# A change to a kernel

A Trainium2 kernel in raw Bass. Each change is traced through the code before it is run; then its result is given, and at the end why.

## The inputs

From the reference program:

~~~python
kernel_name = 'mk_flamingo_gated_d1_seqx_r2_6e1307'
~~~

The reference program's inputs, by name, type and shape:

~~~text
x: float32 [4, 1024, 2048]
ctx_4096: float32 [4, 64, 2048]
g_xattn: float32 [1]
g_ffn: float32 [1]
L0_xattn_Wq: float32 [2048, 2048]
L0_xattn_bq: float32 [2048]
L0_xattn_Wk: float32 [2048, 2048]
L0_xattn_bk: float32 [2048]
L0_ffn_Wq: float32 [64, 2048]
L0_ffn_Wr: float32 [48, 64]
L0_ffn_aux_keys: float32 [512, 64]
L0_ffn_aux_values: float32 [512, 2048]
L0_ffn_Wvd: float32 [128, 2048]
L0_ffn_Wvu: float32 [2048, 128]
L0_ffn_Wu1: float32 [512, 2048]
L0_ffn_bu1: float32 [512]
L0_ffn_Wu2: float32 [1, 512]
L0_ffn_bu2: float32 [1]
L0_ffn_gate_w1: float32 []
L0_ffn_gate_bias: float32 []
L0_ffn_log_rel: float32 [512]
~~~

## The kernel

This version passes the check below. Parts that the changes do not touch are left out, as marked.

~~~python
from contextlib import ExitStack
import concourse.bass as bass
from concourse import mybir
P = 128
D = 2048
KC = D // P
BATCH, SEQ, NCTX = 4, 1024, 64
TILES = BATCH * SEQ // P
PAIRS = TILES // 2
CR = BATCH * NCTX
HU = 512
BOT, RDIM, NSLOT, VB, TOPK = 64, 48, 512, 128, 8
QN = 512
# ... lines 14 to 16 left out
QC = 2 * NCTX
BW = QC + BOT + UA
CWN = NCTX + BOT + HU
# ... lines 20 to 31 left out
def f32(ap):
    return ap.bitcast(F32)
# ... lines 34 to 38 left out
def at(t, i):
    return t[:, bass.ds(i, 1), :].rearrange("p o n -> p (o n)")
class Memory:
    def __init__(self, nc, ctx, tag):
        self.nc, self.ctx, self.tag = nc, ctx, tag
    def sb(self, name, shape, dt=F32):
        return self.ctx.enter_context(self.nc.sbuf_tensor(f"{self.tag}_{name}", shape, dt))
    def ps(self, name, shape=(P, QN), dt=F32):
        return self.ctx.enter_context(self.nc.psum_tensor(f"{self.tag}_{name}", list(shape), dt))
    def sem(self, name):
        return self.ctx.enter_context(self.nc.semaphore(f"{self.tag}_{name}"))
def transpose_group(pe, bank, src, g, ident, rows=P):
    for k in range(4):
        c = 4 * g + k
        ins = pe.transpose(bank[:, k * rows:(k + 1) * rows], src[0:rows, c * P:(c + 1) * P],
                           ident[0:rows, 0:rows])
    return ins
def keys_block(nc, io, scr, keep):
    with ExitStack() as ctx:
        m = Memory(nc, ctx, "ky")
# ... lines 59 to 61 left out
        raw = m.sb("bias_rows", [2 * KC, P])
# ... lines 63 to 77 left out
        turned, hi_done, lo_done = m.sem("turned"), m.sem("hi_done"), m.sem("lo_done")
        product, biased, key_hi, key_lo = m.sem("product"), m.sem("biased"), m.sem("key_hi"), m.sem("key_lo")
        dot_done, row_done = m.sem("dot_done"), m.sem("row_done")
        block = ctx.enter_context(nc.Block())
        wk = io["Wk"].rearrange("(t p) d -> t p d", p=P)
        C = 2 * GROUPS
        def load(sp, n, u):
            sp.dma_start(rows[u][:], wk[bass.ds(n, 1)].rearrange("o p d -> p (o d)")).then_inc(rows_in[u], 16)
        @block.sync
        def _(sp):
            for g in range(GROUPS):
                sp.dma_start(crow[0][:, g * QN:(g + 1) * QN],
                             io["ctx"][0:P, g * QN:(g + 1) * QN]).then_inc(quarter_in[g], 16)
            sp.dma_start(crow[1][:], io["ctx"][P:2 * P, :]).then_inc(rest_in, 16)
            load(sp, 0, 0)
            sp.dma_start(raw[0:KC, :], io["bk"].rearrange("(c p) -> c p", p=P)).then_inc(small_in, 16)
            sp.dma_start(raw[KC:2 * KC, :], io["bq"].rearrange("(c p) -> c p", p=P)).then_inc(small_in, 16)
# ... lines 95 to 98 left out
            sp.dma_start(scr["ctx"], io["ctx"]).then_inc(keep["ctx_stored"], 16)
            with sp.Fori(1, KC // 2) as j:
                for u in range(2):
                    sp.wait_ge(turned, C + GROUPS * (2 * j + u - 1))
                    load(sp, 2 * j + u, u)
            for u in range(2):
                sp.wait_ge(turned, C + GROUPS * (KC + u - 1))
# ... lines 106 to 114 left out
        def _(pe):
            pe.wait_ge(ident_done, 2)
            for n in range(C):
# ... lines 118 to 120 left out
                transpose_group(pe, bank[n % GROUPS], crow[n // GROUPS], n % GROUPS, ident).then_inc(turned, 1)
            for g in range(GROUPS):
# ... lines 123 to 125 left out
                transpose_group(pe, bank[g], rows[0], g, ident).then_inc(turned, 1)
            pe.wait_ge(small_in, 16 * 7)
            pe.transpose(ps_bias[:, 0:2 * KC], raw[:], ident[0:2 * KC, 0:2 * KC]).then_inc(bias_turned, 1)
            def body(j, first=False, last=False):
                for u in range(2):
# ... lines 131 to 133 left out
                    for g in range(GROUPS):
                        pe.wait_ge(lo_done, C + GROUPS * n + g + 1)
                        for c in range(4 * g, 4 * g + 4):
                            ins = split_product(pe, kp[u][:, 0:CR], (T[u][0][:, c, :], T[u][1][:, c, :]),
                                                (ctxT[0][:, c, :], ctxT[1][:, c, :]), c == 0, c == KC - 1)
                        if g == GROUPS - 1:
                            ins.then_inc(product, 1)
# ... lines 141 to 144 left out
                        transpose_group(pe, bank[g], rows[1 - u], g, ident).then_inc(turned, 1)
            body(0, first=True)
            pe.wait_ge(diag_done, 2)
            for r in range(2):
                ins = pe.matmul(ps_mu[:, r * P:(r + 1) * P], ones[:], diag[r][:], start=True, stop=True)
            ins.then_inc(mu_ready, 1)
# ... lines 151 to 159 left out
        def _(act):
            def parts_hi(n, u):
                for g in range(GROUPS):
                    act.wait_ge(turned, C + GROUPS * n + g + 1)
                    act.activation(T[u][0][:, 4 * g:4 * g + 4, :],
                                   bank[g][:].rearrange("p (k n) -> p k n", k=4),
                                   ACT.Copy).then_inc(hi_done, 1)
            def key_parts(n, u):
                act.wait_ge(biased, n + 1)
                act.activation(KT[0][:, bass.ds(n, 1), :].rearrange("p o n -> p (o n)"), kf[u][:],
                               ACT.Copy).then_inc(key_hi, 1)
            def body(j, last=False):
                for u in range(2):
# ... lines 173 to 175 left out
                    if last and u == 0:
                        act.wait_ge(next_in[0], 16)
                        act.activation(T[0][0][:].rearrange("p c x -> p (c x)"), rows[0][:],
                                       ACT.Copy).then_inc(next_hi, 1)
            for n in range(C):
                act.wait_ge(turned, n + 1)
                act.activation(ctx_part(n, 0), bank[n % GROUPS][:].rearrange("p (k n) -> p k n", k=4),
                               ACT.Copy).then_inc(hi_done, 1)
# ... lines 184 to 191 left out
        def _(dve):
            def parts_lo(n, u):
                for g in range(GROUPS):
                    dve.wait_ge(hi_done, C + GROUPS * n + g + 1)
                    dve.tensor_tensor(T[u][1][:, 4 * g:4 * g + 4, :],
                                      bank[g][:].rearrange("p (k n) -> p k n", k=4),
                                      f32(T[u][0][:, 4 * g:4 * g + 4, :]), ALU.subtract).then_inc(lo_done, 1)
            def key_parts(n, u):
                dve.wait_ge(product, n + 1)
                dve.tensor_scalar(kf[u][:], kp[u][:, 0:CR], bias[:, bass.ds(n, 1)], None,
                                  ALU.add).then_inc(biased, 1)
                dve.drain()
                dve.scalar_tensor_tensor(dot[:], kf[u][:], bias[:, bass.ds(KC + n, 1)], dot[:],
                                         ALU.mult, ALU.add).then_inc(dot_done, 1)
                dve.wait_ge(key_hi, n + 1)
                hi = f32(KT[0][:, bass.ds(n, 1), :]).rearrange("p o n -> p (o n)")
                dve.tensor_tensor(KT[1][:, bass.ds(n, 1), :].rearrange("p o n -> p (o n)"), kf[u][:], hi,
                                  ALU.subtract).then_inc(key_lo, 1)
            def body(j, last=False):
                for u in range(2):
# ... lines 212 to 214 left out
                    if last and u == 0:
                        dve.wait_ge(next_hi, 1)
                        dve.tensor_tensor(T[0][1][:].rearrange("p c x -> p (c x)"), rows[0][:],
                                          f32(T[0][0][:]).rearrange("p c x -> p (c x)"),
                                          ALU.subtract).then_inc(next_lo, 1)
            dve.memset(dot[:], 0.0)
            for n in range(C):
                dve.wait_ge(hi_done, n + 1)
                dve.tensor_tensor(ctx_part(n, 1), bank[n % GROUPS][:].rearrange("p (k n) -> p k n", k=4),
                                  f32(ctx_part(n, 0)), ALU.subtract).then_inc(lo_done, 1)
# ... lines 225 to 227 left out
            for r in range(2):
                for k in range(4):
                    dve.bn_stats(stats[r][:, k, :], crow[r][:, k * QN:(k + 1) * QN])
                dve.drain()
                dve.bn_aggr(mv[r][:], stats[r][:])
                dve.drain()
# ... lines 234 to 246 left out
def load_wq(sp, io, rows, sems, n, u):
    wq = io["Wq"].rearrange("(c p) (t x) -> t p c x", p=P, x=P)
    sp.dma_start(rows[u][:].rearrange("p (c x) -> p c x", x=P),
                 wq[bass.ds(n, 1)].rearrange("o p c x -> p (o c) x")).then_inc(sems[u], 16)
def score_weights_block(nc, io, scr, keep):
    with ExitStack() as ctx:
        m = Memory(nc, ctx, "sw")
# ... lines 254 to 263 left out
        block = ctx.enter_context(nc.Block())
        def half(t, h):
            return t[:, h * KC // 2:(h + 1) * KC // 2, :]
        @block.sync
        def _(sp):
            def store(n, u):
                sp.wait_ge(out_lo, n + 1)
                for part in range(2):
                    sp.dma_start(scr["mt"][part, :, bass.ds(n, 1), :].rearrange("p o n -> p (o n)"),
# ... lines 273 to 292 left out
        def _(pool):
            mean = keep["mu_all"][:].unsqueeze(1).broadcast_to([P, KC, CR])
            pool.tensor_tensor(cent[:], f32(ctxT[0][:]), mean, ALU.subtract).then_inc(shifted, 1)
            pool.wait_ge(shifted, 1)
            pool.tensor_tensor(cent[:], cent[:], f32(ctxT[1][:]), ALU.add).then_inc(summed, 1)
            for h in range(2):
                pool.wait_ge(cent_lo, h + 1)
                for part in range(2):
                    pool.dma_start(half(scr["cent"][part], h), f32(half(ctxT[part], h))).then_inc(keep["cent_out"], 16)
        @block.scalar
        def _(act):
            def weights_hi(n, u):
                act.wait_ge(rows_in[u], 8 * (n - u) + 16)
                for h in range(2):
                    act.activation(half(T[u][0], h), half(wq_rows[u], h), ACT.Copy).then_inc(hi_done, 1)
            def step(n, u, j, first=False, ahead=True):
# ... lines 309 to 313 left out
                act.activation(out[u][0], mp[u][:, 0:CR], ACT.Copy).then_inc(out_hi, 1)
# ... lines 315 to 320 left out
            for u in range(2):
                step(4 + u, u, 2)
                act.activation(half(ctxT[0], u), half(cent, u), ACT.Copy).then_inc(cent_hi, 1)
# ... lines 324 to 329 left out
        def _(dve):
            def weights_lo(n, u):
                for h in range(2):
                    dve.wait_ge(hi_done, 2 * (n - 1) + h + 1)
                    dve.tensor_tensor(half(T[u][1], h), half(wq_rows[u], h), f32(half(T[u][0], h)),
                                      ALU.subtract).then_inc(lo_done, 1)
            def step(n, u, ahead=True):
# ... lines 337 to 339 left out
                dve.tensor_tensor(out[u][1], mp[u][:, 0:CR], f32(out[u][0]), ALU.subtract).then_inc(out_lo, 1)
# ... lines 341 to 343 left out
            for u in range(2):
                step(4 + u, u)
                dve.wait_ge(cent_hi, u + 1)
                dve.tensor_tensor(half(ctxT[1], u), half(cent, u), f32(half(ctxT[0], u)),
                                  ALU.subtract).then_inc(cent_lo, 1)
# ... lines 349 to 354 left out
        def _(pe):
            def body(j, first=False):
                for u in range(2):
# ... lines 358 to 360 left out
                    for c in range(KC):
                        if c % (KC // 2) == 0 and not (first and u == 0):
                            pe.wait_ge(lo_done, 2 * (n - 1) + c // (KC // 2) + 1)
                        ins = split_product(pe, mp[u][:, 0:CR], (T[u][0][:, c, :], T[u][1][:, c, :]),
                                            (KT[0][:, c, :], KT[1][:, c, :]), c == 0, c == KC - 1)
                    ins.then_inc(product, 1)
# ... lines 367 to 383 left out
def ffn_block(nc, io, scr, keep):
    with ExitStack() as ctx:
        m = Memory(nc, ctx, "fw")
# ... lines 387 to 403 left out
        turned, hi_done, lo_done = m.sem("turned"), m.sem("hi_done"), m.sem("lo_done")
# ... lines 405 to 411 left out
        block = ctx.enter_context(nc.Block())
# ... lines 413 to 420 left out
        def _(sp):
            sp.dma_start(wr[:], io["Wr"]).then_inc(small_in, 16)
            sp.dma_start(ak[:], io["aux_keys"].rearrange("(t p) b -> p t b", p=P)).then_inc(small_in, 16)
            for half in range(2):
                sp.dma_start(logr[BOT:BOT + 2, half * NSLOT:(half + 1) * NSLOT],
                             io["log_rel"].rearrange("(a n) -> a n", a=1).broadcast_to([2, NSLOT])
                             ).then_inc(small_in, 16)
            for n in range(FFN_RING, len(jobs)):
                sp.wait_ge(turned, GROUPS * (n - FFN_RING + 1))
# ... lines 430 to 434 left out
            sp.dma_start(scr["wvu"], wvuT.rearrange("p c n -> p (c n)")).then_inc(wvu_stored, 16)
            for u in (1, 0):
                last = max(n for n in range(len(jobs)) if ffn_buffer(n) == u)
                sp.wait_ge(turned, GROUPS * (last + 1))
# ... lines 439 to 441 left out
        def _(pe):
            def turn_values(k):
# ... lines 444 to 446 left out
                for t in range(2):
                    ins = pe.transpose(ps_rk[:, t * P:(t + 1) * P], avT[:, t * P:(t + 1) * P], ident[:])
                ins.then_inc(av_turned, 1)
            for n, (r, _) in enumerate(jobs):
                pe.wait_ge(rows_in[ffn_buffer(n)], 16 * (n // FFN_RING + 1))
                for g in range(GROUPS):
                    if n:
                        pe.wait_ge(lo_done, GROUPS * (n - 1) + g + 1)
                    transpose_group(pe, bank[g], rows[ffn_buffer(n)], g, ident, r).then_inc(turned, 1)
                if n in PRODUCTS:
                    pe.wait_ge(lo_done, GROUPS * n)
                    for c in range(KC):
                        ins = split_product(pe, ps_av[:, 0:2 * P], (wvd[0][:, c, :], wvd[1][:, c, :]),
                                            (part[0][:, c, :], part[1][:, c, :]), c == 0, c == KC - 1)
                    ins.then_inc(product, 1)
                if n - 1 in PRODUCTS:
                    turn_values(PRODUCTS.index(n - 1))
                if n == 2:
                    pe.wait_ge(small_in, 16 * 4)
                    for t in range(4):
                        ins = pe.transpose(ps_small[0:BOT, t * P:(t + 1) * P], ak[:, t, :], ident[:])
                    ins.then_inc(keys_turned, 1)
# ... lines 469 to 473 left out
                if n == 4:
# ... lines 475 to 478 left out
                    for t in range(4):
                        ins = pe.transpose(ps_small[:, t * P:(t + 1) * P], ak2[:, t, :], ident[:])
                    ins.then_inc(keys_turned, 1)
# ... lines 482 to 484 left out
        def _(act):
            for n, (r, dst) in enumerate(jobs):
# ... lines 487 to 492 left out
                for g in range(GROUPS):
                    act.wait_ge(turned, GROUPS * n + g + 1)
                    act.activation(dst[0][:, 4 * g:4 * g + 4, :],
                                   bank[g][:, 0:4 * r].rearrange("p (k n) -> p k n", k=4),
                                   ACT.Copy).then_inc(hi_done, 1)
                if n == 2:
                    act.wait_ge(small_in, 16 * 4)
                    act.activation(wr2[:, 0:BOT], wr[:], ACT.Copy)
                    act.activation(wr2[:, BOT:2 * BOT], wr[:], ACT.Copy).then_inc(wr2_done, 1)
                    act.activation(ak2[:, :, 0:BOT], ak[:], ACT.Copy, scale=0.125)
                    act.activation(ak2[:, :, BOT:2 * BOT], ak[:], ACT.Copy, scale=0.125).then_inc(ak2_done, 1)
                if n == 7:
                    act.wait_ge(slot_f32, 2)
                    act.activation(rs1[:, 0:NSLOT], gate2, ACT.Copy)
                    act.activation(rs1[:, NSLOT:2 * NSLOT], akT8, ACT.Copy)
                    act.activation(rs2[BOT:BOT + 2, :], logr[BOT:BOT + 2, :], ACT.Copy).then_inc(slot_hi, 1)
        @block.vector
        def _(dve):
            dve.memset(q2s[BOT:BOT + 2, :].bitcast(F32), 1.0)
            for n, (r, dst) in enumerate(jobs):
                for g in range(GROUPS):
                    turned_group = bank[g][:, 0:4 * r].rearrange("p (k n) -> p k n", k=4)
                    if n == WVU:
                        dve.wait_ge(turned, GROUPS * n + g + 1)
                        dve.tensor_copy(wvuT[:, 4 * g:4 * g + 4, :], turned_group).then_inc(lo_done, 1)
                    else:
                        dve.wait_ge(hi_done, high_parts(n) + g + 1)
                        dve.tensor_tensor(dst[1][:, 4 * g:4 * g + 4, :], turned_group,
                                          f32(dst[0][:, 4 * g:4 * g + 4, :]), ALU.subtract).then_inc(lo_done, 1)
# ... lines 522 to 535 left out
                    dve.wait_ge(rk_ready, 1)
                    dve.tensor_copy(rkT[0:RDIM, :], ps_rk[0:RDIM, :]).then_inc(rk_out, 1)
                if n == 4:
                    dve.wait_ge(g_ready, 1)
                    dve.tensor_scalar(gate2, ps_g[:], 1.0 / float(RDIM) ** 0.5, None, ALU.mult).then_inc(slot_f32, 1)
                    dve.wait_ge(keys_turned, 2)
                    dve.tensor_copy(akT8, ps_small[:]).then_inc(slot_f32, 1)
                if n == 7:
                    dve.wait_ge(slot_hi, 1)
                    dve.tensor_tensor(rs2[0:BOT, 0:NSLOT], gate2[0:BOT, :], f32(rs1[0:BOT, 0:NSLOT]), ALU.subtract)
                    dve.tensor_tensor(rs2[0:BOT, NSLOT:2 * NSLOT], akT8[0:BOT, :],
                                      f32(rs1[0:BOT, NSLOT:2 * NSLOT]), ALU.subtract)
                    dve.tensor_tensor(rs2[BOT:BOT + 1, :], logr[BOT:BOT + 1, :], f32(rs2[BOT:BOT + 1, :]),
                                      ALU.subtract)
            dve.wait_ge(late_in, 32)
            dve.tensor_scalar(keep["wu2"][:], keep["wu2"][:], 0.5, None, ALU.mult)
def load_x(sp, io, rows, sems, t, u):
    sp.dma_start(rows[u][:], io["x"].rearrange("(t p) d -> t p d", p=P)[bass.ds(t, 1)].rearrange("o p d -> p (o d)")
                 ).then_inc(sems[u], 16)
def join_batch_b(sp, scr, done, part, k):
    sp.dma_start(scr["b"][part, :, :, :, k, :],
                 scr[("mt", "cent")[k]][part].rearrange("p c (b n) -> p c b n", n=NCTX)).then_inc(done, 16)
def load_joined_b(sp, scr, keep, b):
    for part in range(2):
        sp.dma_start(f32(keep["bw"][part][:, :, 0:2 * NCTX]),
# ... lines 561 to 577 stand in the diff
            sp.dma_start(f32(keep["bw"][part][:, :, k * NCTX:(k + 1) * NCTX]),
                         scr[name][part, :, :, bass.ds(b * NCTX, NCTX)]).then_inc(keep["b_in"], 16)
def token_block(nc, io, scr, keep):
    with ExitStack() as ctx:
        m = Memory(nc, ctx, "tk")
        ident = keep["ident"]
# ... lines 584 to 590 stand in the diff
        rstd1 = [m.sb(f"rstd1_{u}", [P, 1]) for u in range(2)]
        nscale = m.sb("neg_score_scale", [P, 1])
        neg_max = m.sb("neg_max", [P, 1])
        esum, einv = m.sb("exp_sum", [P, 1]), m.sb("exp_inv", [P, 1])
        hid, act1, hw, picked = (keep["rows"][2][:, k * HU:(k + 1) * HU] for k in range(4))
        ws, wT = (keep["rows"][3][:, k * NSLOT:(k + 1) * NSLOT] for k in range(2))
        rest = keep["rows"][3][:, 2 * NSLOT:D]
        q2, att2 = rest[:, 0:P], [rest[:, (k + 1) * P:(k + 2) * P] for k in range(2)]
        neg_s, e1, junk, junk2 = (rest[:, 3 * P + k * NCTX:3 * P + (k + 1) * NCTX] for k in range(4))
        attS = m.sb("att_stack", [P, P], F32R)
        shift = m.sb("mean_shift", [P, 1])
        mvk = [m.sb(f"mean_var_kept{u}", [P, 2]) for u in range(2)]
        st2 = [m.sb(f"stats2_{u}", [P, 4]) for u in range(2)]
        ve = m.sb("var_eps", [P, 1])
        ve1 = m.sb("var_eps1", [P, 1])
        qS = m.sb("query_stack", [P, P], F32R)
        q2s = keep["q2s"]
        top8, wmax, wneg = m.sb("top8", [P, TOPK]), m.sb("slot_max", [P, 1]), m.sb("slot_neg", [P, 1])
        wsum, winv = m.sb("slot_sum", [P, 1]), m.sb("slot_inv", [P, 1])
        bank = [m.ps(f"bank{i}") for i in range(2)]
        psA, psB = m.ps("hidden_sum"), [m.ps(f"b_sum{u}") for u in range(2)]
        psR, psS, psM = m.ps("router"), m.ps("slots"), m.ps("small")
        cT, tgx = keep["ctxT"], keep["tgx"]
        gram_ps, wide_ps = [psR, psM], [psS, psB[1]]
        spare_z = keep["z"][:].rearrange("p t v -> p (t v)")[:, TILES * VB - 4 * CWN:TILES * VB]
        cw, cw_lo = ([spare_z[:, (2 * k + r) * CWN:(2 * k + r + 1) * CWN] for r in range(2)] for k in range(2))
# ... lines 617 to 623 stand in the diff
            "slot_exp", "w_turned", "w_out", "z_sum", "z_out", "square", "inner", "tanh", "hw", "learned",
            "kept_att", "kept_stats", "poly", "half_bias", "ready", "logged", "log_summed", "all_summed", "unit",
            "squashed", "gated")}
        tgf, names = keep["tgf"], ("ve", "ratio", "one_plus", "flat", "dist", "log", "th", "u", "gate")
        mean, var, rstd, learned = (keep["stats"][:, :, k] for k in range(4))
        v = {n: hw[:, k * TILES:(k + 1) * TILES] for k, n in enumerate(names)}
        total, rowsum, half_bu2 = (hw[:, len(names) * TILES + k:len(names) * TILES + k + 1] for k in range(3))
        ps_total = psA
        x_in, b_in = keep["x_in"], keep["b_in"]
        block = ctx.enter_context(nc.Block())
        G = GROUPS
        def load_batch_cw(sp, b):
# ... lines 636 to 642 stand in the diff
                sp.wait_ge(keep["mt_out"][u], 32 * KC // 2)
            sp.wait_ge(keep["cent_out"], 16 * 4)
            load_batch_b(sp, scr, keep, 0)
            for r in range(2):
                sp.wait_ge(S["cw_low"], r + 1)
                for part, src in ((0, f32(cw_hi[r])), (1, cw_lo[r])):
                    sp.dma_start(scr["cw"][part, r * P:(r + 1) * P, :], src).then_inc(S["cw_stored"], 16)
                if r == 0:
                    sp.wait_ge(S["cw_stored"], 32)
                    load_batch_cw(sp, 0)
            for t in range(2, 8):
                sp.wait_ge(S["turned"], G * (t - 1))
                load_x(sp, io, x, x_in, t, t % 2)
                if t < 6:
                    join_batch_b(sp, scr, S["joined"], *divmod(t - 2, 2))
            sp.wait_ge(S["cw_stored"], 64)
            sp.wait_ge(S["joined"], 64)
            with sp.Fori(1, BATCH) as b:
                for k in range(8):
                    sp.wait_ge(S["turned"], G * (8 * b + k - 1))
                    load_x(sp, io, x, x_in, 8 * b + k, k % 2)
                    if k == 1:
                        sp.wait_ge(S["b_sum"], 8 * b)
                        load_joined_b(sp, scr, keep, b)
                        sp.wait_ge(S["c_sum"], 8 * b)
                        load_batch_cw(sp, b)
            for u in range(2):
                sp.wait_ge(S["turned"], G * (TILES + u - 1))
# ... lines 671 to 673 left out
            load_ctx(sp, scr, keep, 0)
            sp.dma_start(f32(keep["wvu_out"][1]), scr["wvu"]).then_inc(keep["wvu_in"], 16)
            for b in range(1, BATCH):
                load_ctx(sp, scr, keep, b)
        @block.tensor
        def _(pe):
            def turn_x(t, u, g, first=False):
                if not (first and g < 2):
                    pe.wait_ge(S["x_lo"], G * t + g - 1)
                transpose_group(pe, bank[g % 2], x[u], g, ident).then_inc(S["turned"], 1)
            def b_part(t, u, g):
                pe.wait_ge(S["x_lo"], G * t + g + 1)
                for c in range(4 * g, 4 * g + 4):
                    ins = split_product(pe, psB[u][:, 0:BW], (xT[u][0][:, c, :], xT[u][1][:, c, :]),
                                        (bw[0][:, c, :], bw[1][:, c, :]), c == 0, c == KC - 1, True)
                return ins
# ... lines 690 to 700 left out
            def late_route(t, first):
# ... lines 702 to 706 left out
                for bank_, n in ((psR, 0), (psS, NSLOT)):
                    pe.matmul(bank_[:], qS[:], rs1[:, n:n + NSLOT], start=True, stop=False)
                    ins = pe.matmul(bank_[:], q2s[0:BOT + 2, :], rs2[:, n:n + NSLOT], start=False, stop=True)
                ins.then_inc(S["routed"], 1)
            def late_turn_w(t):
                pe.wait_ge(S["slot_exp"], t + 1)
                for k in range(4):
                    ins = pe.transpose(psR[:, k * P:(k + 1) * P], ws[:, k * P:(k + 1) * P], ident[:])
                ins.then_inc(S["w_turned"], 1)
            def late_z(t, more=True):
                pe.wait_ge(S["w_out"], t + 1)
                pe.wait_ge(S["att_lo"], t + 2 if more else t + 1)
                for k in range(4):
                    ins = pe.matmul(z_ps, wT[:, k * P:(k + 1) * P], av[:, k, :], start=(k == 0), stop=(k == 3))
                ins.then_inc(S["z_sum"], 1)
            def tile(t, u, late=True, late_first=False, first=False, last=False, second=False, j=None):
# ... lines 723 to 732 left out
                    late_route(t - 1, late_first)
                a_part(t, u, 0, first)
                if not last:
                    pe.wait_ge(S["centred"], t + 2)
                    turn_x(t + 1, 1 - u, 0)
                a_part(t, u, 1, first)
                if not last:
                    turn_x(t + 1, 1 - u, 1)
                pe.wait_ge(S["att"], t + 1)
                if first:
                    pe.wait_ge(S["cw_scaled"], 2)
                pe.transpose(att_turned_ps, att2[u], ident[:]).then_inc(S["att_turned"], 1)
                a_part(t, u, 2, first)
                if not last:
                    turn_x(t + 1, 1 - u, 2)
                if late:
                    late_turn_w(t - 1)
                a_part(t, u, 3, first)
                if not last:
                    turn_x(t + 1, 1 - u, 3)
                if late:
                    late_z(t - 1)
                pe.wait_ge(S["cw_in"], 48 * b_of(j))
                pe.wait_ge(S["att_hi"], t + 1)
# ... lines 757 to 763 stand in the diff
                return j // 4 + 1
            def context_products(r):
                for c in range(KC):
                    left = tuple(cT[i][:, c, r * P:(r + 1) * P] for i in range(2))
                    split_product(pe, gram_ps[r][:, 0:P], left, left, c == 0, c == KC - 1, True)
                    split_product(pe, gram_ps[r][:, P:P + BOT + UA], left,
                                  (bw[0][:, c, QC:BW], bw[1][:, c, QC:BW]), False, c == KC - 1, True)
# ... lines 771 to 776 stand in the diff
            turn_x(0, 0, 1, first=True)
            context_products(1)
            turn_x(0, 0, 2, first=True)
            turn_x(0, 0, 3, first=True)
            tile(0, 0, late=False, first=True, j=0)
            tile(1, 1, late_first=True, second=True, j=0)
            with pe.Fori(1, PAIRS - 1) as j:
                for u in range(2):
                    tile(2 * j + u, u, j=j)
            tile(TILES - 2, 0, j=PAIRS - 1)
            tile(TILES - 1, 1, j=PAIRS - 1, last=True)
            late_query(TILES - 1)
            late_route(TILES - 1, False)
            late_turn_w(TILES - 1)
            late_z(TILES - 1, more=False)
            pe.wait_ge(S["log_summed"], 1)
            pe.matmul(ps_total[:, 0:1], keep["ones"][:], rowsum, start=True, stop=True).then_inc(S["all_summed"], 1)
        @block.scalar
        def _(act):
            def centre(t, u):
                act.wait_ge(S["mean_var"], t + 1)
                act.activation(x[u][:], x[u][:], ACT.Identity, bias=nmean[u][:, 0:1]).then_inc(S["centred"], 1)
            def x_hi(t, u, g):
                act.wait_ge(S["turned"], G * t + g + 1)
                act.activation(xT[u][0][:, 4 * g:4 * g + 4, :], bank[g % 2][:].rearrange("p (k n) -> p k n", k=4),
                               ACT.Copy).then_inc(S["x_hi"], 1)
# ... lines 803 to 809 left out
            def late_q_hi(t, first):
# ... lines 811 to 813 left out
                act.activation(qS[:], q_turned_ps, ACT.Copy)
                act.activation(q2s[0:BOT, :], q_turned_ps[0:BOT, :], ACT.Copy).then_inc(S["q_hi"], 1)
            def att_hi(t):
                act.wait_ge(S["att_turned"], t + 1)
                act.activation(attS[:], att_turned_ps, ACT.Copy).then_inc(S["att_hi"], 1)
# ... lines 819 to 821 left out
            def late_w_out(t, first):
# ... lines 823 to 825 left out
                act.activation(wT, psR[:], ACT.Copy).then_inc(S["w_out"], 1)
# ... lines 827 to 829 left out
            def tile(t, u, late=True, late_first=False, last=False, ahead=True):
# ... lines 831 to 836 left out
                if not last:
                    x_hi(t + 1, 1 - u, 0)
                if late:
                    late_exp(t - 1)
                if not last:
                    x_hi(t + 1, 1 - u, 1)
                att_hi(t)
                if not last:
                    x_hi(t + 1, 1 - u, 2)
                if late:
                    late_w_out(t - 1, late_first)
                if not last:
                    x_hi(t + 1, 1 - u, 3)
                if ahead:
                    centre(t + 2, u)
            def context_hi(r):
                act.wait_ge(S["cw_scaled"], r + 1)
                act.activation(cw_hi[r], cw[r], ACT.Copy).then_inc(S["cw_high"], 1)
            for t in range(2):
                centre(t, t)
            context_hi(0)
            act.wait_ge(S["cw_product"], 2)
            for g in range(G):
                x_hi(0, 0, g)
            context_hi(1)
            tile(0, 0, late=False)
            tile(1, 1, late_first=True)
            with act.Fori(1, PAIRS - 1) as j:
                for u in range(2):
                    tile(2 * j + u, u)
            tile(TILES - 2, 0, ahead=False)
            tile(TILES - 1, 1, last=True, ahead=False)
            t = TILES - 1
# ... lines 870 to 878 stand in the diff
            act.wait_ge(S["half_bias"], 1)
            act.activation(v["th"], learned, ACT.Tanh, bias=half_bu2, scale=0.5).then_inc(S["unit"], 1)
            act.wait_ge(keep["wvu_in"], 16)
            act.activation(keep["wvu_out"][0], f32(keep["wvu_out"][1]), ACT.Copy).then_inc(keep["wvu_hi"], 1)
            act.wait_ge(S["squashed"], 1)
            act.activation(v["gate"], v["u"], ACT.Tanh, scale=0.5).then_inc(S["gated"], 1)
        @block.gpsimd
        def _(pool):
            def power(out, in_, tmp):
                pool.tensor_tensor(tmp, in_, keep["eps"][:], ALU.add)
                pool.drain()
                return pool.tensor_tensor(out, tmp, keep["minus_half"][:], ALU.pow)
            def first_rstd(t, u):
                pool.drain()
                pool.wait_ge(S["mean_var"], t + 1)
                power(rstd1[u][:], mv[u][:, 1:2], ve1[:]).then_inc(S["rstd1"], 1)
            def late(t, u):
                pool.drain()
                pool.wait_ge(S["var1"], t + 1)
                power(st2[u][:, 2:3], st2[u][:, 1:2], ve[:]).then_inc(S["rstd2"], 1)
                pool.wait_ge(S["hidden"], t + 1)
                if not (isinstance(t, int) and t == 0):
                    pool.wait_ge(S["learned"], t)
                pool.tensor_tensor(hw, hid, keep["wu2"][:], ALU.mult).then_inc(S["hw"], 1)
                pool.wait_ge(S["poly"], t + 1)
                pool.tensor_tensor(act1, act1, hid, ALU.mult).then_inc(S["inner"], 1)
                pool.wait_ge(S["learned"], t + 1)
                pool.tensor_copy(keep["stats"][:, bass.ds(t, 1), :].rearrange("p o n -> p (o n)"),
                                 st2[u][:]).then_inc(S["kept_stats"], 1)
            def keep_att(t, u):
                pool.wait_ge(S["att"], t + 1)
# ... lines 910 to 915 stand in the diff
                first_rstd(t, t)
            keep_att(0, 0)
            first_rstd(2, 0)
            late(0, 0)
            keep_att(1, 1)
            first_rstd(3, 1)
            with pool.Fori(1, PAIRS - 1) as j:
                for u in range(2):
                    t = 2 * j + u
                    late(t - 1, 1 - u)
                    keep_att(t, u)
                    first_rstd(t + 2, u)
            for t in (TILES - 2, TILES - 1):
                late(t - 1, 1 - t % 2)
                keep_att(t, t % 2)
            late(TILES - 1, 1)
            context_low(pool, keep, keep["ctx_hi"], keep["ctx_lo"], 0)
            pool.wait_ge(keep["wvu_hi"], 1)
            pool.tensor_tensor(keep["wvu_out"][1], f32(keep["wvu_out"][1]), f32(keep["wvu_out"][0]),
                               ALU.subtract).then_inc(keep["wvu_lo"], 1)
        @block.vector
        def _(dve):
            def moments_of(u, j, quarters):
                dve.wait_ge(x_in[u], 16 * j + 16)
                for k in quarters:
                    dve.bn_stats(stats[:, k, :], x[u][:, k * QN:(k + 1) * QN])
            def moments(u):
                dve.drain()
                dve.bn_aggr(mv[u][:], stats[:])
                dve.drain()
                dve.tensor_scalar(nmean[u][:], mv[u][:, 0:1], -1.0, None, ALU.mult).then_inc(S["mean_var"], 1)
            def x_lo(t, u, g):
                dve.wait_ge(S["x_hi"], G * t + g + 1)
                dve.tensor_tensor(xT[u][1][:, 4 * g:4 * g + 4, :], bank[g % 2][:].rearrange("p (k n) -> p k n", k=4),
                                  f32(xT[u][0][:, 4 * g:4 * g + 4, :]), ALU.subtract).then_inc(S["x_lo"], 1)
            def soft_scores(t, u, batch):
# ... lines 952 to 954 left out
                dve.drain()
                dve.wait_ge(S["b_sum"], t + 1)
                dve.scalar_tensor_tensor(neg_s, psB[u][:, 0:NCTX], nscale[:, 0:1], at(keep["bq_rows"], batch),
                                         ALU.mult, ALU.subtract)
                dve.drain()
                dve.tensor_reduce(neg_max[:], neg_s, AX.X, ALU.min).then_inc(S["neg_scores"], 1)
            def soft_att(t, u, first):
                dve.wait_ge(S["exp"], t + 1)
                dve.reciprocal(einv[:], esum[:])
                dve.drain()
                if not first:
                    dve.wait_ge(S["kept_att"], t - 1)
                dve.tensor_scalar(att2[u][:, 0:NCTX], e1, einv[:, 0:1], None, ALU.mult)
                dve.tensor_scalar(att2[u][:, NCTX:2 * NCTX], e1, einv[:, 0:1], None,
                                  ALU.mult).then_inc(S["att"], 1)
            def att_lo(t):
                dve.wait_ge(S["att_hi"], t + 1)
                dve.tensor_tensor(attS[NCTX:P, :], att_turned_ps[NCTX:P, :], f32(attS[NCTX:P, :]),
                                  ALU.subtract).then_inc(S["att_lo"], 1)
            def late_stats(t, u, batch, first):
# ... lines 975 to 977 left out
                dve.tensor_tensor_reduce(junk, psB[u][:, NCTX:2 * NCTX], att2[u][:, 0:NCTX],
                                         keep["cov_scale"][:, 0:1], mvk[u][:, 1:2],
                                         ALU.mult, ALU.add, st2[u][:, 1:2]).then_inc(S["var1"], 1)
                dve.scalar_tensor_tensor(junk2, att2[u][:, 0:NCTX], 1.0, at(keep["mu_scaled"], batch),
                                         ALU.mult, ALU.mult, accum_out=shift[:])
                dve.drain()
# ... lines 984 to 993 left out
            def late_q_lo(t):
                dve.wait_ge(S["q_hi"], t + 1)
                dve.tensor_tensor(qS[BOT:P, :], q_turned_ps[BOT:P, :], f32(qS[BOT:P, :]),
                                  ALU.subtract).then_inc(S["q_lo"], 1)
# ... lines 998 to 1000 left out
            def late_slots(t):
# ... lines 1002 to 1004 left out
                dve.drain()
                dve.match_replace(picked, top8[:], psR[:], PICKED)
                dve.drain()
                dve.tensor_scalar(picked, picked, PICKED, OUT_OF_RANGE, ALU.is_lt, ALU.mult)
                dve.drain()
                dve.tensor_tensor_reduce(ws, psS[:], picked, 1.0, -3.0e38, ALU.add, ALU.max, wmax[:])
                dve.drain()
# ... lines 1012 to 1017 left out
            def late_z(t):
                dve.wait_ge(S["slot_exp"], t + 1)
                dve.reciprocal(winv[:], wsum[:])
                dve.drain()
                dve.wait_ge(S["z_sum"], t + 1)
                dve.tensor_scalar(keep["z"][:, bass.ds(t, 1), :].rearrange("p o n -> p (o n)"), z_ps,
                                  winv[:, 0:1], None, ALU.mult).then_inc(S["z_out"], 1)
            def gates():
                def op(f, *args, **kw):
                    ins = f(*args, **kw)
                    dve.drain()
                    return ins
# ... lines 1030 to 1035 left out
                dve.drain()
                op(dve.tensor_scalar, v["dist"], v["one_plus"], 1.0, None, ALU.subtract)
# ... lines 1038 to 1094 left out
            def context_scale(r):
                dve.wait_ge(S["cw_product"], r + 1)
                dve.tensor_scalar(cw[r][:, CWN - UB:CWN], wide_ps[r][:, 0:UB], tgx[:, 0:1], None, ALU.mult)
                dve.tensor_scalar(cw[r][:, NCTX:CWN - UB], gram_ps[r][:, P:P + BOT + UA], tgx[:, 0:1], None,
                                  ALU.mult)
                for k in range(2):
                    own = slice(k * NCTX, (k + 1) * NCTX)
                    ins = dve.tensor_scalar(cw[r][own, 0:NCTX], gram_ps[r][own, own], tgx[own, 0:1], 0.5,
                                            ALU.mult, ALU.mult)
                ins.then_inc(S["cw_scaled"], 1)
            def context_lo(r):
                dve.wait_ge(S["cw_high"], r + 1)
                dve.tensor_tensor(cw_lo[r], cw[r], f32(cw_hi[r]), ALU.subtract).then_inc(S["cw_low"], 1)
# ... lines 1108 to 1133 left out
def output_block(nc, io, keep):
    with ExitStack() as ctx:
        m = Memory(nc, ctx, "ob")
        ident = keep["ident"]
        (ctx1, ctx2), wvu = keep["ctx_out"], keep["wvu_out"]
# ... lines 1139 to 1141 left out
        azT = [keep["Z"][u][:, 0:2 * P] for u in range(2)]
        zl = [keep["Z"][u][:, 2 * P:3 * P] for u in range(2)]
        turn_ps = [m.ps(f"turned{u}") for u in range(2)]
        po = [m.ps(f"out{n}") for n in range(4)]
        x_in = keep["out_x_in"]
        stored = [m.sem(f"stored{s}") for s in range(RING)]
        S = {n: m.sem(n) for n in ("scaled", "turned", "hi", "lo", "affine", "summed", "added")}
        block = ctx.enter_context(nc.Block())
        xout = io["out"].rearrange("(t p) d -> t p d", p=P)
        FULL, REST = TILES // RING, TILES % RING
        @block.sync
        def _(sp):
            for s in range(2, RING):
                load_x(sp, io, x, x_in, s, s)
            def body(j, count):
                for s in range(count):
                    sp.wait_ge(stored[s], 16 * j)
                    load_x(sp, io, x, x_in, RING * j + s, s)
            with sp.Fori(1, FULL) as j:
                body(j, RING)
            body(FULL, REST)
        @block.gpsimd
        def _(pool):
            for b in range(1, BATCH):
                context_low(pool, keep, keep["ctx_hi"], keep["ctx_lo"], b)
        @block.tensor
        def _(pe):
            def turn(t, u):
                pe.wait_ge(S["scaled"], t + 1)
                pe.transpose(turn_ps[u][:, 0:P], az[u][:, 0:P], ident[:])
                pe.transpose(turn_ps[u][:, P:2 * P], az[u][:, P:2 * P], ident[:]).then_inc(S["turned"], 1)
            def chunk(t, u, n, b, first):
                if not first:
# ... lines 1175 to 1183 stand in the diff
                for s in range(count):
                    t, u = RING * j + s, s % 2
                    pe.wait_ge(S["lo"], t + 1)
                    for n in range(4):
                        chunk(t, u, n, t // 8, first and s == 0)
                        if n == 1 and not (last and s == count - 1):
                            turn(t + 1, 1 - u)
            pe.wait_ge(keep["wvu_lo"], 1)
            pe.wait_ge(keep["ctx_lo"], 1)
            turn(0, 0)
            body(0, first=True)
            pe.wait_ge(keep["ctx_lo"], BATCH)
            with pe.Fori(1, FULL) as j:
                body(j)
            body(FULL, REST, last=True)
        @block.scalar
        def _(act):
            def hi(t, u):
                act.wait_ge(S["turned"], t + 1)
                act.activation(azT[u], turn_ps[u][:, 0:2 * P], ACT.Copy).then_inc(S["hi"], 1)
            def affine(t, s, j):
                act.wait_ge(x_in[s], 16 * j + 16)
                act.activation(x[s][:], x[s][:], ACT.Identity, bias=keep["f_0"][:, bass.ds(t, 1)],
                               scale=keep["f_x"][:, bass.ds(t, 1)]).then_inc(S["affine"], 1)
            def store(t, s):
                act.wait_ge(S["added"], 4 * t + 4)
                act.dma_start(xout[bass.ds(t, 1)].rearrange("o p d -> p (o d)"), x[s][:]).then_inc(stored[s], 16)
            def body(j, count=RING, first=False, last=False):
                for s in range(count):
                    t = RING * j + s
                    if not (last and s == count - 1):
                        hi(t + 1, 1 - s % 2)
                        affine(t + 1, (s + 1) % RING, j + (s + 1) // RING)
                    store(t, s)
                    if first and s < 2:
                        context_high(act, keep, keep["ctx_hi"], s + 2)
            hi(0, 0)
            affine(0, 0, 0)
            context_high(act, keep, keep["ctx_hi"], 1)
# ... lines 1223 to 1229 left out
        def _(dve):
            def scale(t, u):
                f_att, f_z = keep["f_att"][:, bass.ds(t, 1)], keep["f_z"][:, bass.ds(t, 1)]
                for half in range(2):
                    dve.tensor_scalar(az[u][:, half * NCTX:(half + 1) * NCTX], at(keep["att"], t), f_att, None,
                                      ALU.mult)
                dve.tensor_scalar(az[u][:, P:2 * P], at(keep["z"], t), f_z, None, ALU.mult).then_inc(S["scaled"], 1)
            def lo(t, u):
                dve.wait_ge(S["hi"], t + 1)
                dve.tensor_tensor(azT[u][NCTX:P, 0:P], turn_ps[u][NCTX:P, 0:P], f32(azT[u][NCTX:P, 0:P]),
                                  ALU.subtract)
                dve.tensor_tensor(zl[u], turn_ps[u][:, P:2 * P], f32(azT[u][:, P:2 * P]),
                                  ALU.subtract).then_inc(S["lo"], 1)
            def add(t, s, n):
# ... lines 1244 to 1246 left out
                cols = slice(n * QN, (n + 1) * QN)
                dve.tensor_tensor(x[s][:, cols], x[s][:, cols], po[n][:], ALU.add).then_inc(S["added"], 1)
# ... lines 1249 to 1265 left out
def gated_cross_attention_and_memory(nc, io):
    scr = {
        "mt": nc.dram_tensor("scratch_mt", [2, P, KC, CR], F32).ap(),
        "cent": nc.dram_tensor("scratch_centred", [2, P, KC, CR], F32).ap(),
        "b": nc.dram_tensor("scratch_b", [2, P, KC, BATCH, 2, NCTX], F32).ap(),
        "cw": nc.dram_tensor("scratch_cw", [2, CR, CWN], F32).ap(),
        "ctx": nc.dram_tensor("scratch_ctx", [CR, D], F32).ap(),
        "wvu": nc.dram_tensor("scratch_wvu", [P, D], F32).ap(),
    }
    with ExitStack() as outer:
        m = Memory(nc, outer, "k")
        keep = {
            "ident": m.sb("ident", [P, P]), "ones": m.sb("ones", [P, P]),
            "mu_all": m.sb("mu_all", [P, CR]), "mu_scaled": m.sb("mu_scaled", [P, BATCH, NCTX]),
            "bq_rows": m.sb("bq_rows", [P, BATCH, NCTX]), "bias_cols": m.sb("bias_cols", [P, 2 * KC]),
            "stats": m.sb("stats", [P, TILES, 4]),
            "att": m.sb("att", [P, TILES, NCTX]), "z": m.sb("z", [P, TILES, VB]),
            "rows": [m.sb(f"rows{u}", [P, D]) for u in range(FFN_RING)],
            "Z": [m.sb(f"turned{i}", [P, KC * CR], F32R) for i in range(2)],
        }
        way_out = m.sb("way_out", [P, 2 * CWN], F32R)
        keep["mt"] = [[way_out[:, (2 * u + i) * CR:(2 * u + i + 1) * CR] for i in range(2)] for u in range(2)]
        keep["cw_hi"] = [way_out[:, r * CWN:(r + 1) * CWN] for r in range(2)]
# ... lines 1289 to 1293 left out
        for n in ("ctx_hi", "ctx_lo", "ctx_stored", "cent_out", "b_in", "wvu_in", "wvu_hi", "wvu_lo"):
            keep[n] = m.sem(n)
        for n, count in (("wq_in", 2), ("ffn_in", FFN_RING), ("x_in", 2), ("mt_out", 2), ("ctx_in", BATCH),
                         ("out_x_in", OUT_RING)):
            keep[n] = [m.sem(f"{n}{i}") for i in range(count)]
        with ExitStack() as first:
# ... lines 1300 to 1302 left out
            keys_block(nc, io, scr, keep)
            score_weights_block(nc, io, scr, keep)
        with ExitStack() as second:
# ... lines 1306 to 1309 left out
            keep["ctx_out"] = [w[:, 0:BATCH * D].rearrange("p (b d) -> p b d", d=D) for w in W]
            keep["wvu_out"] = [w[:, BATCH * D:(BATCH + 1) * D] for w in W]
            with ExitStack() as third:
# ... lines 1313 to 1318 left out
                ffn_block(nc, io, scr, keep)
                token_block(nc, io, scr, keep)
            output_block(nc, io, keep)
_INS = {"x": "x", "ctx_4096": "ctx", "g_xattn": "g_xattn", "g_ffn": "g_ffn", "L0_xattn_Wq": "Wq",
# ... lines 1323 to 1327 left out
_SHAPES = {"x": (BATCH * SEQ, D), "ctx": (CR, D), "g_xattn": (1, 1), "g_ffn": (1, 1), "bu2": (1, 1),
# ... lines 1329 to 1346 left out
~~~

## The check

Each version is built for the chip and then run in the instruction-level simulator with its race detector on. The run must end, and the outputs must be finite and agree with the reference within bounds. A version can fail by a data race, a semaphore race, a deadlock, NaN or inf, wrong values, a read of memory that it has not written, or a refusal by the build. The simulator fills memory that was never written with NaN and refuses most reads of bytes that still belong to an earlier tile.

## Change 1, to the kernel above

~~~diff
--- before.py
+++ after.py
@@ -561,17 +561,17 @@
                      scr["b"][part, :, :, bass.ds(b, 1), :, :].rearrange("p c o k n -> p c (o k n)")
                      ).then_inc(keep["b_in"], 16)
 def load_ctx(sp, scr, keep, b):
-    sp.dma_start(f32(keep["ctx_out"][1][0:NCTX, b, :]),
-                 scr["ctx"][b * NCTX:(b + 1) * NCTX, :]).then_inc(keep["ctx_in"][b], 16)
-def context_high(act, keep, done, b, halves=(0, 1)):
+    for half in range(2):
+        sp.dma_start(f32(keep["ctx_out"][1][half * NCTX:(half + 1) * NCTX, b, :]),
+                     scr["ctx"][b * NCTX:(b + 1) * NCTX, :]).then_inc(keep["ctx_in"][b], 16)
+def context_high(act, keep, done, b):
     hi, raw = keep["ctx_out"]
-    act.wait_ge(keep["ctx_in"][b], 16)
-    for half in halves:
-        act.activation(hi[half * NCTX:(half + 1) * NCTX, b, :], f32(raw[0:NCTX, b, :]), ACT.Copy).then_inc(done, 1)
+    act.wait_ge(keep["ctx_in"][b], 32)
+    act.activation(hi[:, b, :], f32(raw[:, b, :]), ACT.Copy).then_inc(done, 1)
 def context_low(pool, keep, high_done, done, b):
     hi, raw = keep["ctx_out"]
-    pool.wait_ge(high_done, 2 * (b + 1))
-    pool.tensor_tensor(raw[0:NCTX, b, :], f32(raw[0:NCTX, b, :]), f32(hi[0:NCTX, b, :]), ALU.subtract).then_inc(done, 1)
+    pool.wait_ge(high_done, b + 1)
+    pool.tensor_tensor(raw[:, b, :], f32(raw[:, b, :]), f32(hi[:, b, :]), ALU.subtract).then_inc(done, 1)
 def load_batch_b(sp, scr, keep, b):
     for part in range(2):
         for k, name in enumerate(("mt", "cent")):
@@ -584,7 +584,7 @@
         bw, wu, rs1, rs2, av = keep["bw"], keep["wu"], keep["rs1"], keep["rs2"], keep["av"]
         x = keep["rows"]
         xT = [tuple(z[:, i * D:(i + 1) * D].rearrange("p (c n) -> p c n", n=P) for i in range(2)) for z in keep["Z"]]
-        cw1, cw2 = m.sb("cw_stack", [P, CWN], F32R), m.sb("cw_low", [NCTX, CWN], F32R)
+        cw1, cw2 = m.sb("cw_stack", [P, CWN], F32R), m.sb("cw_low", [P, CWN], F32R)
         stats = m.sb("stats", [P, 4, 6])
         mv = [m.sb(f"mean_var{u}", [P, 2]) for u in range(2)]
         nmean = [m.sb(f"nmean{u}", [P, 1]) for u in range(2)]
@@ -617,7 +617,7 @@
         cw_hi = keep["cw_hi"]
         att_turned_ps, q_turned_ps, z_ps = psM[:, 0:P], psM[:, P:2 * P], psM[:, 2 * P:2 * P + VB]
         S = {n: m.sem(n) for n in (
-            "cw_product", "cw_scaled", "cw_high", "cw_low", "cw_stored", "cw_in", "joined", "turned", "x_hi",
+            "cw_product", "cw_padded", "cw_scaled", "cw_high", "cw_low", "cw_stored", "cw_in", "joined", "turned", "x_hi",
             "x_lo", "b_sum", "c_sum", "centred",
             "mean_var", "rstd1", "neg_scores", "exp", "att", "att_turned", "att_hi", "att_lo",
             "var1", "rstd2", "query", "q_turned", "q_hi", "q_lo", "hidden", "routed", "slots",
@@ -636,7 +636,7 @@
             for half in range(2):
                 sp.dma_start(f32(cw1[half * NCTX:(half + 1) * NCTX, :]),
                              scr["cw"][0, bass.ds(b * NCTX, NCTX), :]).then_inc(S["cw_in"], 16)
-            sp.dma_start(f32(cw2[:]), scr["cw"][1, bass.ds(b * NCTX, NCTX), :]).then_inc(S["cw_in"], 16)
+            sp.dma_start(f32(cw2[0:NCTX, :]), scr["cw"][1, bass.ds(b * NCTX, NCTX), :]).then_inc(S["cw_in"], 16)
         @block.sync
         def _(sp):
             for u in range(2):
@@ -757,7 +757,7 @@
                 pe.wait_ge(S["att_lo"], t + 1)
                 for out, n0, n1 in ((psB[u][:, NCTX:BW], 0, CWN - UB), (psA[:, 0:UB], CWN - UB, CWN)):
                     pe.matmul(out, attS[:], cw1[:, n0:n1], start=False, stop=False, skip_group_check=True)
-                    ins = pe.matmul(out, attS[0:NCTX, :], cw2[:, n0:n1], start=False, stop=True,
+                    ins = pe.matmul(out, attS[:], cw2[:, n0:n1], start=False, stop=True,
                                     skip_group_check=True)
                 ins.then_inc(S["c_sum"], 1)
             def b_of(j):
@@ -771,6 +771,7 @@
                     ins = split_product(pe, wide_ps[r][:, 0:UB], left, (wu[0][:, c, :], wu[1][:, c, :]), c == 0,
                                         c == KC - 1)
                 ins.then_inc(S["cw_product"], 1)
+            pe.wait_ge(S["cw_padded"], 1)
             context_products(0)
             pe.wait_ge(S["centred"], 1)
             turn_x(0, 0, 0, first=True)
@@ -870,9 +871,8 @@
             late_square(t)
             late_q_hi(t, False)
             late_tanh(t)
-            context_high(act, keep, keep["ctx_hi"], 0, (0,))
+            context_high(act, keep, keep["ctx_hi"], 0)
             late_exp(t)
-            context_high(act, keep, keep["ctx_hi"], 0, (1,))
             late_w_out(t, False)
             act.wait_ge(S["ready"], 1)
             act.activation(v["log"], v["one_plus"], ACT.Ln).then_inc(S["logged"], 1)
@@ -910,6 +910,9 @@
                 pool.tensor_copy(keep["att"][:, bass.ds(t, 1), :].rearrange("p o n -> p (o n)"),
                                  att2[u][:, 0:NCTX]).then_inc(S["kept_att"], 1)
             pool.memset(keep["minus_half"][:], -0.5)
+            pool.drain()
+            pool.memset(f32(cw2[NCTX:P, :]), 0.0).then_inc(S["cw_padded"], 1)
+            pool.drain()
             pool.memset(keep["eps"][:], EPS).then_inc(S["kept_stats"], 1)
             pool.drain()
             for t in range(2):
@@ -1175,9 +1178,9 @@
                     pe.wait_ge(S["added"], 4 * t + n - 3)
                 cols = slice(n * QN, (n + 1) * QN)
                 c1 = ctx1[:, bass.ds(b, 1), cols].rearrange("p o n -> p (o n)")
-                c2 = ctx2[0:NCTX, bass.ds(b, 1), cols].rearrange("p o n -> p (o n)")
+                c2 = ctx2[:, bass.ds(b, 1), cols].rearrange("p o n -> p (o n)")
                 pe.matmul(po[n][:], azT[u][:, 0:P], c1, start=True, stop=False)
-                pe.matmul(po[n][:], azT[u][0:NCTX, 0:P], c2, start=False, stop=False)
+                pe.matmul(po[n][:], azT[u][:, 0:P], c2, start=False, stop=False)
                 split_product(pe, po[n][:], (azT[u][:, P:2 * P], zl[u]), (wvu[0][:, cols], wvu[1][:, cols]),
                               False, True).then_inc(S["summed"], 1)
             def body(j, count=RING, first=False, last=False):
~~~

### Trace

1. The diff, hunk by hunk.
 - `load_ctx`: two DMAs per batch into rows 0:64 and 64:128 of `keep["ctx_out"][1]`, so `ctx_in[b]` rises by 32. `context_high`: one full-partition ACT copy, wait 32, one increment of `ctx_hi`. `context_low`: full-partition Pool subtract, wait `b + 1`.
 - `cw2`: shape [64, CWN] becomes [128, CWN].
 - New semaphore `cw_padded`.
 - `load_batch_cw`: destination `cw2[0:NCTX, :]`.
 - `cw2` matmul in PE's `tile`: contraction over 128 rows of `attS` and `cw2`.
 - PE: `pe.wait_ge(S["cw_padded"], 1)` before `context_products(0)`.
 - ACT tail: one `context_high` for batch 0 instead of two halves.
 - Pool start: drain, memset of `cw2[64:128]`, drain.
 - `output_block.chunk`: `c2` and its `azT` operand over 128 partitions.

2. Load counts. For b=0 SP issues two DMAs, both on `ctx_in[0]`, reaching 32. `act.wait_ge(keep["ctx_in"][b], 32)` asks for the whole sum. The Trainium skill's DMA page warns that two DMAs in flight on one semaphore make an intermediate value meaningless. Here no printed wait uses 16 any longer, and 32 needs all increments of both. Each batch has its own semaphore, so the loads of b=1 cannot fill b=0's count. The destinations are disjoint partition halves. Both read `scr["ctx"][b*64:(b+1)*64, :]`, rows 0..63 for b=0 and 192..255 for b=3, inside CR=256.

3. Is `ctx_hi` counted consistently? ACT calls run in order: b=0 at the token tail, b=1 after `affine(0, 0, 0)`, then `context_high(..., s + 2)` for s=0,1 gives 2 and 3. The values are 1, 2, 3, 4. Pool waits 1 for b=0 in the token block, then 2, 3, 4 in the output block. All increments come from ACT completions in that order, so value b+1 means batch b is converted. Old code counted two per batch and waited `2 * (b + 1)`; the constants change together.

4. Is the in-place subtraction safe? ACT reads `raw[:, b, :]` and writes `hi[:, b, :]`. Pool then reads both and writes `raw`. `pool.wait_ge(high_done, b + 1)` orders the ACT read before the Pool write. PE waits `ctx_lo` 1 before the first body, and `ctx_lo` BATCH before the loop. With the first body's tiles in batch 0 (t // 8 = 0), only batch 0 is read early. RING's value is not printed, but the tile-to-batch mapping is unaltered and the counts of `ctx_lo` are still one per batch.

5. New bytes: rows 64:128 of `W[1]` in the columns of batch b. Could a last reader there still be active when `load_ctx` starts? The waits at lines 671 to 673 and the carving of W are left out. What the print shows: the visible matmul operands `bw`, `wu` and `av` are read over all partitions, and `rs2` over rows 0 to 65. The old load wrote rows 0:64 of the same columns at the same point, which already needed the last such reader to be finished; the old ACT copy also wrote all 128 rows of `W[0]`. The printed tensors confined to rows 64 and above are `logr[BOT:BOT + 2]` slices, used inside `ffn_block` only, a block earlier. No printed reader lives in the upper rows alone, so the old ordering covers the new rows.

6. ACT tail deadlock? ACT now waits for 32 where it waited for 16, at the same program point. The second DMA is issued by SP directly after the first with no wait between them. The single call precedes `late_exp(t)`, as the first half-call did. The removed second call carried no other wait or increment. `context_low` in the Pool tail waits 1 and gets it from this call. Nothing closes a cycle.

7. `cw2` size. CWN = 64 + 64 + 512 = 640, so a row is 2,560 bytes. The allocator reserves a tensor's bytes on all 128 partitions even at 64 rows, hence no growth. One extra semaphore brings the token block's dictionary to 52 names.

8. Who writes `cw2[64:128]` before the first read? Only `pool.memset(f32(cw2[NCTX:P, :]), 0.0).then_inc(S["cw_padded"], 1)`. It starts at partition 64 and is an SBUF operand, legal for Pool. PE executes `pe.wait_ge(S["cw_padded"], 1)` before `context_products(0)`, long before `tile(0, 0, ...)` issues the first `cw2` matmul. That increment belongs to the memset itself, so it signals completion. Nothing else increments `cw_padded`.

9. Does any later write touch the padding? `load_batch_cw` writes `f32(cw2[0:NCTX, :])` only, for b=0, some middle b=2 and b=3; the zeros persist. The DMA rewrite of rows 0:64 is still held by `sp.wait_ge(S["c_sum"], 8 * b)`, and `c_sum` is on the last of the group's matmuls, so 8b means tile 8b−1 has read `cw2`. `cw_in` keeps three DMAs, 48 per batch, and `48 * b_of(j)` matches: j=0 gives 48, j=4 gives 96, j=15 gives 192.

10. Could the early memset hit bytes of an FFN tensor still being stored, such as `wvuT`? The store signals local `wvu_stored`; its wait sits in left-out lines. `wvuT`'s place is unseen too. The semaphore is not in `keep`, and DVE's `stats` and `nmean` in the token block are also written early after the block boundary. Nothing printed shows an outstanding access there.

11. Values in the `cw2` matmul of `tile`. `attS` rows 0:64 hold the high part and rows 64:128 the low part. The new product is hi·cw_lo + lo·0, finite because `att` is finite and the padding is zero. It equals the old sum. Both `attS` halves are ready: `pe.wait_ge(S["att_lo"], t + 1)` precedes the pair. Flags and output columns are untouched, so PSUM accumulation is unchanged.

12. Values in `chunk`. `azT` rows 0:64 are high, rows 64:128 low. `c1` is the high context in both halves, as before. `c2` now has the low context in both halves, so the sum gains lo·lo, the missing exact term. `pe.wait_ge(S["lo"], t + 1)` covers the upper rows of `azT`. Both operands have 128 partitions and `c2` is 512 columns, one bank.

13. Pool's start: minus_half memset, drain, padding memset, drain, eps memset, drain. None waits on PE, so the PE wait is always met. The `kept_stats` increment remains on the eps memset, preserving its offset of one. The extra drains remove no ordering.

14. Weighing. No fault follows from the printed lines. The riskiest new access is the full-height PE read of `cw2`, closed by `pe.wait_ge(S["cw_padded"], 1)`; next is the upper-half load into W[1], resting on the same unseen waits as the lower half. The forecast is that the version passes.

Verdict before the run: it passes the check (chance of passing: 91 in 100).

### Result

The version passed the check. It also gave the right result on a Trainium2 chip.

## Why change 1 passed

A near version failed with a data race:

~~~text
RaceCondition: Serialization hazard (Pool instruction with Q7 core 4 writing SBUF partitions 64-79 then Pool instruction with Q7 core 0 writing SBUF partitions 64-79): the earlier instruction is Pool instruction #16 and engine Pool is only synchronized with Pool instructions through #15 when the current instruction issues; two Q7 cores both reading, or both writing, the same 16 SBUF partitions at the same time can corrupt data and hang the Pool engine (seen on trn2 hardware). Make the Pool engine wait for the earlier instruction's completion before it issues the current one.
Earlier instruction:
[cut]
~~~

From that version to this one:

~~~diff
--- before.py
+++ after.py
@@ -911,5 +911,7 @@
                                  att2[u][:, 0:NCTX]).then_inc(S["kept_att"], 1)
             pool.memset(keep["minus_half"][:], -0.5)
+            pool.drain()
             pool.memset(f32(cw2[NCTX:P, :]), 0.0).then_inc(S["cw_padded"], 1)
+            pool.drain()
             pool.memset(keep["eps"][:], EPS).then_inc(S["kept_stats"], 1)
             pool.drain()
~~~

The riskiest place is the start of the Pool queue. Three memsets follow each other there, and `f32(cw2[NCTX:P, :])` starts at partition 64 while `keep["minus_half"][:]` and `keep["eps"][:]` are, by their full slices, most likely operands starting at partition 0. Q7 cores are counted from the operand's start partition. Partitions 64-79 therefore belong to core 4 in a full-height memset and to core 0 in the padding memset. The `pool.drain()` on each side of the padding memset keeps the two mappings apart.

The near version lacks exactly these two drains. Its message names core 4 writing 64-79, then core 0 writing 64-79. That order fits the pair `minus_half` memset, then padding memset, so the first drain is likely the one the message concerns. The reverse pair, padding then `eps`, would be held by the second drain; a version lacking only that one was not run.

The deciding rule comes from the message: two Q7 cores must not both write the same 16 partitions at once. The Trainium skill's GPSIMD page adds that consecutive Pool instructions are no barrier between cores. The read side is closed separately: `pe.wait_ge(S["cw_padded"], 1)` precedes every matmul reading `cw2`, and later loads write only `cw2[0:NCTX, :]`.

The trace in hindsight. The forecast was right. Step 8 decided the padding read. Step 13 listed both new drains but said only "The extra drains remove no ordering", missing that they are what separates core 4 from core 0 on partitions 64-79; step 8 called the partition-64 start legal without asking which core writes there. Step 14 named the PE read as the riskiest access, although the Pool write order was the place that failed in the near version.

Step 5 is false as worded: "No printed reader lives in the upper rows alone"; `f32(attS[NCTX:P, :])` and `f32(rs2[BOT:BOT + 1, :])` are such reads. Steps 5 and 10 rested on left-out lines for the layout of W, `wvuT` and the waits; the pass settles those doubts for the simulator.

To carry over. When a Pool instruction on an operand starting at partition 64 is put between Pool instructions on full-height operands, recount the Q7 cores from each start partition and check that Pool waits for completion on both sides.
